# Gated cross-attention followed by an eight-expert gather-and-scatter feed-forward layer

A Trainium2 kernel in raw Bass, and a series of changes to it. Each change is traced through the code, then its result is given.

The kernel first runs attention over pairs of batch rows, storing updated and normalised rows, and then runs eight experts in turn. For each expert Pool gathers token rows and current sums from DRAM by index. The tensor engine forms the up products in PSUM, the scalar engine applies the gelu, the vector engine makes the low parts that the split products need, except expert 0's `w_lo`, which Pool makes, and the tensor engine accumulates the down products in four `ps_down` banks, one per tile. The vector engine adds the bias to the gathered sums, adds the scaled product, and Pool scatters the new rows back to `out`. Each engine has its own instruction stream; counting semaphores alone order the streams, and the waits are written as running totals over experts, steps and tiles.

## The inputs

The reference program's inputs, by name, type and shape:

~~~text
x: float32 [16, 128, 256]
ctx_1024: float32 [16, 128, 256]
L0_xattn_q_w: float32 [256, 256]
L0_xattn_k_w: float32 [256, 256]
L0_xattn_norm_w: float32 [256]
L0_xattn_gate_w: float32 [256, 256]
L0_xattn_gate_b: float32 [256]
L0_ffn_combine_weights: float32 [2048, 8]
L0_ffn_top_idx: int32 [512, 8]
L0_ffn_W1: float32 [8, 256, 1024]
L0_ffn_b1: float32 [8, 1024]
L0_ffn_W2: float32 [8, 1024, 256]
L0_ffn_b2: float32 [8, 256]
~~~

## The kernel

This version passes the check below. Parts that the changes do not touch are left out, as marked.

~~~python
import concourse.bass as bass
from concourse import mybir
from contextlib import ExitStack
def build_xattn_moe(nc, x_in, ctx_in, q_w, k_w, norm_w, gate_w, gate_b, comb_w, top_idx, W1, b1, W2, b2, out):
    F32, F32R, BF16, I32, U32 = (mybir.dt.float32, mybir.dt.float32r, mybir.dt.bfloat16,
                                 mybir.dt.int32, mybir.dt.uint32)
    ALU, ACT = mybir.AluOpType, mybir.ActivationFunctionType
    ds = bass.ds
    P = 128
    NB, S, H = x_in.shape
    N = NB * S
    KH = H // P
    NPAIR = NB // 2
    SCALE = float(H) ** -0.5
    C, NE = top_idx.shape
    FF = W1.shape[2]
    NF = FF // P
    NT = C // P
    ROW = H + NE
    LN_EPS, RMS_EPS = 1e-5, 1e-6
    PIECE = 512
    W1C = KH * FF
    WC = W1C + NF * H
    X_GROUPS = ((0, 2), (2, 4), (4, 10), (10, NB))
    IDX_PARTS = 8
    NCH = 4
    CH = WC // NCH
    DUP = 1024.0
    SKIP = 4096.0
    MASKED = -1e30
    LAST = 7
    NG = 4
    assert NPAIR == LAST + 1 and NE == LAST + 1
    ctx = ExitStack()
    with ctx:
        def sb(name, shape, dt=F32):
            return ctx.enter_context(nc.sbuf_tensor(name, shape, dt))
        def sem(name):
            return ctx.enter_context(nc.semaphore(name))
        rows_dram = nc.dram_tensor("token_rows", [N, ROW], F32, kind="Internal").ap()
# ... lines 41 to 112 left out
        banks = [ctx.enter_context(nc.psum_tensor(f"bank{i}", [P, 512], F32)) for i in range(8)]
        ps_hnT = banks[0][:, :].rearrange("p (k b t) -> p k b t", k=KH, b=2)
        ps_cT = banks[1][:, :].rearrange("p (k b t) -> p k b t", k=KH, b=2)
        ps_q = banks[2][:, :].rearrange("p (k t) -> p k t", k=KH)
        ps_log = [banks[3][:, 0:2 * S], banks[4][:, 0:2 * S]]
        ps_gate = banks[5][:, :].rearrange("p (b t) -> p b t", b=2)
        ps_pT = banks[6][:, :].rearrange("p (b j s) -> p b j s", b=2, j=2)
        ps_pv = banks[7][:, :].rearrange("p (b t) -> p b t", b=2)
        ps_up = banks[0:2]
        ps_xT = banks[2:4]
        ps_up_last = [banks[2], banks[1]]
        ps_down = [b[:, 0:H] for b in banks[4:8]]
        ps_xT0 = [[banks[2 + 4 * half + k][:, 0:C // 2] for k in range(KH)] for half in range(2)]
        x_in_s = [sem(f"x_loaded{g}") for g in range(4)]
        c_in_s = [sem(f"ctx_loaded{s}") for s in range(2)]
        wts_in = sem("qk_weights_loaded")
        gatew_in = sem("gate_weight_loaded")
        bc_in = sem("broadcasts_loaded")
        nwT_in = sem("norm_w_by_partition_loaded")
        bias_in = sem("bias_loaded")
# ... lines 133 to 139 left out
        seen_rdy = sem("seen_weights_ready")
        warm_rdy = sem("warm_up_operand_ready")
        setup_mm = sem("setup_products")
        setup_ev = sem("setup_evacuated")
        setup_lo = sem("setup_low_parts")
        idx_rdy = sem("idx_float_ready")
        st_x = sem("x_stats")
        pow_rdy = sem("x_pow_done")
        x_steps = sem("x_stats_steps")
        h_rdy = sem("h_ready")
        hn_rdy = sem("hn_ready")
        n_rdy = sem("normed_ready")
        hnT_mm = sem("hn_transposed")
        cT_mm = sem("context_transposed")
        hnT_lo_rdy = sem("hnT_low_part")
        nT_ev = sem("normedT_ready")
        cT_ev = sem("contextT_ready")
        q_mm = sem("query_product")
        q_ev = sem("qT_ready")
        log_mm = sem("logits_product")
        log_rdy = sem("masked_logits_max")
        neg_rdy = sem("neg_max_ready")
        exp_rdy = sem("exp_done")
        pT_mm = sem("probs_transposed")
        pT_ev = sem("probsT_ready")
        gate_mm = sem("gate_product")
        gate_rdy = sem("gate_logit_ready")
        tanh_rdy = sem("tanh_done")
        pv_mm = sem("values_product")
        last_steps = sem("last_pair_steps")
        ri_rdy = sem("inverse_sum_ready")
        diff_rdy = sem("diff_ready")
        mix_rdy = sem("mixed_ready")
        xh_rdy = sem("x_plus_h_ready")
        x2_rdy = sem("x2_ready")
        st2 = sem("x2_stats")
        ve_rdy = sem("x2_var_eps_ready")
        rstd_rdy = sem("x2_rstd_ready")
        shift_rdy = sem("x2_shift_ready")
        xn_rdy = sem("xn2_ready")
        x2_out = [sem(f"x2_stored{s}") for s in range(2)]
        xn_out = [sem(f"xn2_stored{s}") for s in range(2)]
        whi_rdy = sem("w_hi_ready")
        wlo0_rdy = sem("expert0_w_lo_ready")
        wlo_rdy = sem("w_lo_ready")
        xg_in = [sem(f"rows_gathered{s}") for s in range(2)]
        first_rows_in = [sem(f"first_rows_gathered{t}") for t in range(NT)]
        acc_in = [sem(f"sums_gathered{t}") for t in range(NT)]
        last_up_half = sem("last_up_first_half")
        scat = sem("sums_scattered")
        xT_mm = sem("rows_transposed")
        xhi_rdy = sem("x_hi_ready")
        xlo_rdy = sem("x_lo_ready")
        up_mm = sem("up_product")
        g_rdy = sem("gelu_done")
        last_g_half = sem("last_gelu_first_half")
        last_glo_half = sem("last_g_lo_first_half")
        glo_rdy = sem("g_lo_ready")
# ... lines 198 to 205 left out
        block = ctx.enter_context(nc.Block(no_gpsimd_drain=True))
        def take_waits(eng):
            eng.sem_inc(waits_taken, 1)
        def each_item(eng, body):
            body(0, 0, 0)
            with eng.Fori(0, 3) as i:
                body(2 * i + 1, 1, i)
                body(2 * i + 2, 0, i + 1)
            body(LAST, 1, 3)
        def each_pair(eng, body):
            body(0, 0, 0)
            with eng.Fori(0, 2) as i:
                body(2 * i + 1, 1, i)
                body(2 * i + 2, 0, i + 1)
            body(LAST - 2, 1, 2)
            body(LAST - 1, 0, 3)
            body(LAST, 1, 3)
        def has_second_next(pair):
            return not isinstance(pair, int) or pair + 2 < NPAIR
        def steps_of(e):
            if is_first(e):
                return [(0, 0), (1, 0), (0, 1), (1, 1)] + [(f, None) for f in range(2, NF)]
            return [(f, None) for f in range(NF)]
        def steps_before(e):
            return 0 if is_first(e) else NF * e + 2
        def steps_until(e):
            return NF * e + NF + 2
        def side_work(e, j):
            if is_first(e):
                return {0: None, 1: 0, 2: None, 3: 1}.get(j, j - 2)
            return j
        def step_slots(half):
            return slice(0, C) if half is None else slice(half * C // 2, (half + 1) * C // 2)
        def step_tiles(half):
            return range(NT) if half is None else range(half * NT // 2, (half + 1) * NT // 2)
        def x_parts_before(e):
            return 0 if is_first(e) else KH * e + KH
        def is_first(item):
            return isinstance(item, int) and item == 0
        def is_last(item):
            return isinstance(item, int) and item == LAST
        def w_chunk(e, c):
            if c < KH:
                return W1[ds(e, 1), c * P:(c + 1) * P, :].rearrange("e p f -> p (e f)")
            t = NF // (NCH - KH)
            return W2[ds(e, 1), (c - KH) * t * P:(c - KH + 1) * t * P, :].rearrange("e (f p) d -> p (e f) d", p=P)
        def w_chunk_dst(c):
            dst = w_raw[:, c * CH:(c + 1) * CH]
            return dst if c < KH else dst.rearrange("p (f d) -> p f d", d=H)
        @block.sync
        def _(sp):
            x_v = x_in.rearrange("b s h -> s b h")
            c_v = ctx_in.rearrange("b s h -> s b h")
            def row_broadcast(dst, vec):
                n = vec.shape[0]
                return sp.dma_start(dst, vec.rearrange("(a h) -> a h", a=1).broadcast_to([P, n]))
            def load_x(g, b0, b1_):
                sp.dma_start(x3[:, b0:b1_, :], x_v[:, b0:b1_, :]).then_inc(x_in_s[g], 16)
            def load_ctx(p):
                sp.dma_start(cnat[:, p % 2, :, :], c_v[:, 2 * p:2 * p + 2, :]).then_inc(c_in_s[p % 2], 16)
            def load_weight(n, w, loaded):
                sp.dma_start(wts[:, n, :, :], w.rearrange("(k p) h -> p k h", p=P)).then_inc(loaded, 16)
# ... lines 268 to 288 left out
            def load_lists(part):
                n = C * NE // IDX_PARTS
                row_broadcast(idx_rows[:, part * n:(part + 1) * n],
                              top_idx.rearrange("c e -> (c e)")[part * n:(part + 1) * n]).then_inc(idxrows_in, 16)
# ... lines 293 to 296 left out
            for r in range(NPAIR):
# ... lines 298 to 314 left out
                if r % 2 == 1:
                    sp.wait_ge(wlo0_rdy, r + 1)
                    sp.dma_start(w_chunk_dst(r // 2), w_chunk(1, r // 2)).then_inc(w_in[r // 2], 16)
            sp.wait_ge(pv_mm, NPAIR)
            row_broadcast(b2_bc, b2.rearrange("e h -> (e h)")).then_inc(b2_in, 16)
            with sp.Fori(2, NE) as e:
# ... lines 321 to 324 left out
        def _(pool):
# ... lines 326 to 329 left out
            g.memset(causal[:, :], 0.0).then_inc(consts, 1)
            pool.wait_ge(consts, 3)
            g.affine_select(out=ident[:, :], in_=ident[:, :], compare_op=ALU.not_equal, fill=1.0, base=0,
                            pattern=[[-1, P]], channel_multiplier=1).then_inc(ident_rdy, 1)
            g.affine_select(out=causal[:, 0:S], in_=causal[:, 0:S], compare_op=ALU.is_ge, fill=MASKED, base=0,
                            pattern=[[-1, S]], channel_multiplier=1).then_inc(ident_rdy, 1)
            def x_powers(b0, b1_, n):
                pool.wait_ge(st_x, n)
                g.tensor_tensor(pow_out[:, :, b0:b1_], pow_in[:, :, b0:b1_], half_neg[:, :, b0:b1_], ALU.pow)\
                    .then_inc(pow_rdy, 1)
            def normed_rows(p, s):
                pool.wait_ge(hn_rdy, 2 * p + 2)
                g.tensor_tensor(normed[:, s, :, :].rearrange("p b h -> p (b h)"),
                                hn[:, s, :, :].rearrange("p b h -> p (b h)"), norm_w_bc[:, :], ALU.mult)\
                    .then_inc(n_rdy, 1)
            x_powers(0, 2, 1)
            x_powers(2, 4, 2)
            pool.wait_ge(bc_in, 48)
            normed_rows(0, 0)
            def rstd(r, s):
                pool.wait_ge(ve_rdy, r + 1)
                g.tensor_tensor(rstd2[:, s, :], var_eps[:, s, :], half_neg[:, 0, 0:2], ALU.pow).then_inc(rstd_rdy, 1)
            def expert0_lo(p):
                pool.wait_ge(whi_rdy, p + 1)
                col = ds(p * PIECE, PIECE)
                g.tensor_tensor(w_lo[:, 0, col], w_raw[:, col], w_hi[:, 0, col].bitcast(F32), ALU.subtract)\
                    .then_inc(wlo0_rdy, 1)
            def attention(p, s, use):
                pool.wait_ge(h_rdy, 2 * p + 2)
                g.tensor_tensor(x_plus_h[:, s, :], x_all[:, ds(p * (2 * H), 2 * H)],
                                h[:, s, :, :].rearrange("p b h -> p (b h)"), ALU.add).then_inc(xh_rdy, 1)
# ... lines 361 to 363 left out
                if not is_last(p):
                    if not is_first(p):
                        pool.wait_ge(pv_mm, p)
                        take_waits(pool)
                    normed_rows(p + 1, 1 - s)
                if is_first(p):
# ... lines 370 to 375 left out
            def seen_tile(t):
                g.affine_select(out=seen[:, t, :], in_=seen[:, t, :], compare_op=ALU.is_ge, fill=DUP, base=-t,
                                pattern=[[1, C]], channel_multiplier=-NT).then_inc(seen_rdy, 1)
            pool.wait_ge(pv_mm, NPAIR)
            g.memset(seen, 1.0).then_inc(consts, 1)
            pool.wait_ge(consts, 4)
            for t in range(NT - 1):
                seen_tile(t)
# ... lines 384 to 386 left out
            idx = bass.IndirectOffsetOnAxis
            flat = out.rearrange("b s h -> (b s) h")
            def list_of(e, t):
                return idx(idx_all[:, t, e:e + 1].bitcast(U32), 0)
            def gather_rows(e, s):
                for t in range(NT):
                    g.indirect_dma_start(xg[:, s, t, :], None, rows_dram, list_of(e, t)).then_inc(xg_in[s], 16)
            def gather_sums(e):
                for t in range(NT):
                    g.indirect_dma_start(accg[:, t, :], None, flat, list_of(e, t)).then_inc(acc_in[t], 16)
            def scatter_sums(e):
                for t in range(NT):
                    pool.wait_ge(acc_in[t], 16 * e + 16)
                    take_waits(pool)
                for t in range(NT):
                    pool.wait_ge(new_rdy, NT * e + t + 1)
                    take_waits(pool)
                    g.indirect_dma_start(flat, idx(sidx[:, t:t + 1].bitcast(U32), 0), newrow[:, t, :], None,
                                         bounds_check=N - 1, oob_is_err=False).then_inc(scat, 16)
            pool.wait_ge(comb_in, 16)
            for s in range(2):
                pool.wait_ge(xn_out[s], 16 * (NPAIR // 2) + 16 + 16 * s)
                pool.wait_ge(x2_out[s], 16 * (NPAIR // 2) + 16)
            pool.wait_ge(idx_in, 16)
            for t in range(NT):
                g.indirect_dma_start(xg[:, 0, t, :], None, rows_dram, list_of(0, t)).then_inc(first_rows_in[t], 16)
            gather_rows(1, 1)
            def expert(e, s):
                if e > 0:
                    scatter_sums(e - 1)
                    pool.wait_ge(scat, 16 * NT * e)
                    take_waits(pool)
                gather_sums(e)
                if e + 2 < NE:
                    pool.wait_ge(fac_rdy, e + 1)
                    take_waits(pool)
                    gather_rows(e + 2, s)
            for e in range(NE):
                expert(e, e % 2)
            scatter_sums(LAST)
            pool.wait_ge(scat, 16 * NT * NE)
        @block.scalar
        def _(act):
# ... lines 430 to 433 left out
            def normed_transposed(p, s):
                for k in range(KH):
                    a.activation(keysT[:, s, :, k, 0:S], ps_hnT[:, k, :, :], ACT.Copy, scale=norm_wT[:, k:k + 1])\
                        .then_inc(nT_ev, 1)
            def hn_transposed(p, s):
                act.wait_ge(hnT_mm, p + 1)
                a.copy(hnT_hi[:, s, :, :], ps_hnT.rearrange("p k b t -> p k (b t)"))
            def query(p):
                act.wait_ge(q_mm, p + 1)
                a.copy(qT[:, :, :], ps_q).then_inc(q_ev, 1)
            def context_transposed(p, s):
                act.wait_ge(cT_mm, p + 1)
                a.copy(keysT[:, s, :, :, S:2 * S].rearrange("p b k t -> p k b t"), ps_cT).then_inc(cT_ev, 1)
            def M_high(m):
                act.wait_ge(setup_mm, m + 1)
                a.activation(M_hi[:, m, :], ps_log[m], ACT.Copy, scale=norm_wT[:, m:m + 1]).then_inc(setup_ev, 1)
            act.wait_ge(warm_rdy, 1)
            a.activation(rinv[:, :], junk[:, 0:2], ACT.Copy, scale=1.0)
            act.wait_ge(nwT_in, 16)
            M_high(0)
            hn_transposed(0, 0)
# ... lines 455 to 457 left out
            context_transposed(0, 0)
            act.wait_ge(setup_mm, 3)
            a.copy(gateT_hi[:, :, :], ps_gate).then_inc(setup_ev, 1)
            hn_transposed(1, 1)
            normed_transposed(1, 1)
            def normalised_x2(r, s, use):
                act.wait_ge(xn_out[s], 16 * use + 16)
                act.wait_ge(shift_rdy, r + 1)
                for b in range(2):
                    a.activation(xn2[:, s, b, :], x2[:, s, b, :], ACT.Identity, bias=shift2[:, s, b:b + 1],
                                 scale=rstd2[:, s, b:b + 1]).then_inc(xn_rdy, 1)
            def expert0_hi(p):
                col = ds(p * PIECE, PIECE)
                a.copy(w_hi[:, 0, col], w_raw[:, col]).then_inc(whi_rdy, 1)
            def attention(p, s, use):
                for b in range(2):
                    act.wait_ge(neg_rdy, 2 * p + b + 1)
                    a.activation(probs[:, b, :], probs[:, b, :], ACT.Exp, bias=neg_mx[:, b:b + 1], scale=SCALE,
                                 accum_out=rsum[:, b:b + 1]).then_inc(exp_rdy, 1)
                if has_second_next(p):
                    hn_transposed(p + 2, s)
                act.wait_ge(pT_mm, p + 1)
                a.copy(probsT, ps_pT).then_inc(pT_ev, 1)
                if has_second_next(p):
                    normed_transposed(p + 2, s)
                act.wait_ge(gate_rdy, 2 * p + 2)
                a.activation(gate_t, gate_t, ACT.Tanh, scale=0.5).then_inc(tanh_rdy, 1)
                if not is_last(p):
                    query(p + 1)
                    context_transposed(p + 1, 1 - s)
                if is_first(p):
                    for c in range(NCH):
                        act.wait_ge(w_in[c], 16)
                if not is_last(p):
                    expert0_hi(p)
# ... lines 493 to 496 left out
            expert0_hi(NPAIR - 1)
            act.wait_ge(setup_mm, 4)
            a.copy(biasT[:, :], banks[0][:, 0:NE * NF]).then_inc(setup_ev, 1)
            def x_hi_part(e, s):
                for k in range(KH):
                    act.wait_ge(xT_mm, x_parts_before(e) + k + 1)
                    a.copy(x_hi[:, s, k, :], ps_xT[k][:, :]).then_inc(xhi_rdy, 1)
            def first_x_hi(half):
                for k in range(KH):
                    act.wait_ge(xT_mm, KH * half + k + 1)
                    a.copy(x_hi[:, 0, k, step_slots(half)], ps_xT0[half][k]).then_inc(xhi_rdy, 1)
            a.activation(rinv[:, :], junk[:, 0:2], ACT.Gelu_apprx_tanh)
            first_x_hi(0)
            def expert(e, s, use):
                for j, (f, half) in enumerate(steps_of(e)):
                    c = step_slots(half)
                    bias = biasT[:, ds(e * NF + f, 1)]
                    if is_last(e) and j == NF - 1:
                        for part in range(2):
                            c = step_slots(part)
                            if part == 0:
                                act.wait_ge(last_up_half, 1)
                            else:
                                act.wait_ge(up_mm, steps_until(e))
                            a.activation(g32[:, f % NG, c], ps_up_last[part][:, c], ACT.Gelu_apprx_tanh, bias=bias)
                            a.activation(g_hi[f % NG][:, c], ps_up_last[part][:, c], ACT.Gelu_apprx_tanh, bias=bias)\
                                .then_inc(last_g_half if part == 0 else g_rdy, 1)
                        continue
                    act.wait_ge(up_mm, steps_before(e) + j + 1)
                    a.activation(g32[:, f % NG, c], ps_up[j % 2][:, c], ACT.Gelu_apprx_tanh, bias=bias)
                    a.activation(g_hi[f % NG][:, c], ps_up[j % 2][:, c], ACT.Gelu_apprx_tanh, bias=bias)\
                        .then_inc(g_rdy, 1)
                    if is_first(e) and j == 1:
                        first_x_hi(1)
                    part = side_work(e, j)
                    if part is not None and not is_last(e):
                        if part % 2 == 0:
                            act.wait_ge(w_in[part // 2], 16 * e + 32)
                        col = slice(part * PIECE, (part + 1) * PIECE)
                        a.copy(w_hi[:, 1 - s, col], w_raw[:, col]).then_inc(whi_rdy, 1)
                        if part == 4:
                            x_hi_part(e + 1, 1 - s)
            each_item(act, expert)
        @block.vector
        def _(dve):
# ... lines 542 to 552 left out
            def x_variances(b0, b1_):
                dve.wait_ge(x_steps, steps[0])
                v.tensor_scalar(pow_in[:, 0, b0:b1_], mv[:, b0:b1_, 1], LN_EPS, None, ALU.add)
                v.tensor_scalar(pow_in[:, 1, b0:b1_], mv[:, b0:b1_, 1], 1.0 + RMS_EPS, LN_EPS * RMS_EPS,
                                ALU.mult, ALU.add).then_inc(st_x, 1)
# ... lines 558 to 567 left out
            def hn_rows(p, s):
                for b in range(2):
                    v.tensor_scalar(hn[:, s, b, :], x_all[:, ds((2 * p + b) * H, H)], mvf[:, ds(4 * p + 2 * b, 1)],
                                    pow_out[:, 1, ds(2 * p + b, 1)], ALU.subtract, ALU.mult).then_inc(hn_rdy, 1)
            def h_rows(p, s, reused=True):
                if reused:
                    dve.wait_ge(xh_rdy, p - 1)
                    dve.wait_ge(diff_rdy, 2 * p - 2)
                for b in range(2):
                    v.tensor_scalar(h[:, s, b, :], x_all[:, ds((2 * p + b) * H, H)], mvf[:, ds(4 * p + 2 * b, 1)],
                                    pow_out[:, 0, ds(2 * p + b, 1)], ALU.subtract, ALU.mult).then_inc(h_rdy, 1)
            def M_low(m):
                dve.wait_ge(setup_ev, m + 1)
                v.scalar_tensor_tensor(M_lo[:, m, :], ps_log[m], norm_wT[:, m:m + 1], M_hi[:, m, :].bitcast(F32),
                                       ALU.mult, ALU.subtract).then_inc(setup_lo, 1)
            def hnT_low(p, s):
                dve.wait_ge(nT_ev, 2 * p + 2)
                v.tensor_tensor(hnT_lo[:, s, :, :], ps_hnT.rearrange("p k b t -> p k (b t)"),
                                hnT_hi[:, s, :, :].bitcast(F32), ALU.subtract).then_inc(hnT_lo_rdy, 1)
# ... lines 587 to 608 left out
            def finish_diff(p, s):
                for b in range(2):
                    if b == 0:
                        dve.wait_ge(pv_mm, p + 1)
                        dve.wait_ge(ri_rdy, p + 1)
                    v.scalar_tensor_tensor(diff[:, b, :], ps_pv[:, b, :], rinv[:, b:b + 1], h[:, s, b, :],
                                           ALU.mult, ALU.subtract).then_inc(diff_rdy, 1)
            def mix(p):
                dve.wait_ge(tanh_rdy, p + 1)
                dve.wait_ge(diff_rdy, 2 * p + 2)
                d = diff[:, :, :].rearrange("p b h -> p (b h)")
                v.scalar_tensor_tensor(d, gate_t, 1.0, d, ALU.add, ALU.mult).then_inc(mix_rdy, 1)
# ... lines 621 to 627 left out
            def stats2(p, s):
                dve.wait_ge(x2_rdy, p + 1)
                for b in range(2):
                    v.bn_stats(bn6b[:, b, :], x2[:, s, b, :]).then_inc(st2, 1)
# ... lines 632 to 638 left out
            def shift(r, s):
                dve.wait_ge(rstd_rdy, r + 1)
                v.scalar_tensor_tensor(shift2[:, s, :], mv2[:, s, :, 0], -1.0, rstd2[:, s, :], ALU.mult, ALU.mult)\
                    .then_inc(shift_rdy, 1)
            def attention(p, s, use):
# ... lines 644 to 657 left out
                for b in range(2):
                    dve.wait_ge(log_rdy, 2 * p + b + 1)
                    v.tensor_scalar(neg_mx[:, b:b + 1], mx[:, b:b + 1], -SCALE, None, ALU.mult).then_inc(neg_rdy, 1)
                if not is_first(p):
                    mix(p - 1)
# ... lines 663 to 702 left out
            def last_pair_diff(b):
                v.scalar_tensor_tensor(diff[:, b, :], ps_pv[:, b, :], rinv[:, b:b + 1], h[:, last_s, b, :],
                                       ALU.mult, ALU.subtract).then_inc(last_steps, 1)
            dve.wait_ge(mix_rdy, NPAIR - 1)
            dve.wait_ge(ri_rdy, NPAIR)
            dve.wait_ge(pv_mm, NPAIR)
            last_pair_diff(0)
            last_pair_diff(1)
            shift(NPAIR - 2, 1 - last_s)
            dve.wait_ge(tanh_rdy, NPAIR)
            for b in range(2):
                dve.wait_ge(last_steps, b + 1)
                v.scalar_tensor_tensor(diff[:, b, :], gate_t[:, b * H:(b + 1) * H], 1.0, diff[:, b, :],
                                       ALU.add, ALU.mult).then_inc(last_steps, 1)
            dve.wait_ge(xh_rdy, NPAIR)
            dve.wait_ge(x2_out[last_s], 16 * (NPAIR // 2))
            for b in range(2):
                dve.wait_ge(last_steps, b + 3)
                x2_half = v.scalar_tensor_tensor(x2[:, last_s, b, :], diff[:, b, :], 0.5,
                                                 x_plus_h[:, last_s, b * H:(b + 1) * H], ALU.mult, ALU.add)
                x2_half.then_inc(last_steps if b == 0 else x2_rdy, 1)
            for b in range(2):
                if b == 0:
                    dve.wait_ge(last_steps, 5)
                else:
                    dve.wait_ge(x2_rdy, NPAIR)
                v.bn_stats(bn6b[:, b, :], x2[:, last_s, b, :]).then_inc(st2, 1)
            aggr2(NPAIR - 1, last_s)
            shift(NPAIR - 1, last_s)
            def first_x_lo(half):
                for k in range(KH):
                    c = step_slots(half)
                    dve.wait_ge(xhi_rdy, KH * half + k + 1)
                    v.tensor_tensor(x_lo[:, 0, k, c], ps_xT0[half][k], x_hi[:, 0, k, c].bitcast(F32), ALU.subtract)\
                        .then_inc(xlo_rdy, 1)
            first_x_lo(0)
            def x_lo_part(e, s):
                for k in range(KH):
                    dve.wait_ge(xhi_rdy, x_parts_before(e) + k + 1)
                    v.tensor_tensor(x_lo[:, s, k, :], ps_xT[k][:, :], x_hi[:, s, k, :].bitcast(F32), ALU.subtract)\
                        .then_inc(xlo_rdy, 1)
            def add_bias(e, tiles):
                dve.wait_ge(fac_rdy, e + 1)
                for t in tiles:
                    dve.wait_ge(acc_in[t], 16 * e + 16)
                    v.scalar_tensor_tensor(accg[:, t, :], b2_bc[:, ds(e * H, H)], factor[:, t:t + 1], accg[:, t, :],
                                           ALU.mult, ALU.add).then_inc(accb_rdy, 1)
            def new_sums(e, tiles):
                for t in tiles:
                    dve.wait_ge(accb_rdy, NT * e + t + 1)
                    dve.wait_ge(out_mm, NT * e + t + 1)
                    v.scalar_tensor_tensor(newrow[:, t, :], ps_down[t], factor[:, t:t + 1],
                                           accg[:, t, :], ALU.mult, ALU.add).then_inc(new_rdy, 1)
            TOTALS_AT = (1, 2, 3, 4)
            rows_by_expert = idx_rows[:, :].rearrange("p (c e) -> p e c", e=NE)
            def slot_total(e, t):
                v.scalar_tensor_tensor(junk[:, :], rows_by_expert[:, ds(e, 1), :].rearrange("p a c -> p (a c)"),
                                       idx_f[:, ds(t * NE + e, 1)], seen[:, t, :], ALU.is_equal, ALU.mult,
                                       accum_out=total[:, t:t + 1]).then_inc(tot_rdy, 1)
            def expert(e, s, use):
                for j, (f, half) in enumerate(steps_of(e)):
                    c = step_slots(half)
                    if j == 1 and not is_first(e):
                        new_sums(e - 1, range(NT))
                    if is_last(e) and j == NF - 1:
                        for part in range(2):
                            c = step_slots(part)
                            if part == 0:
                                dve.wait_ge(last_g_half, 1)
                            else:
                                dve.wait_ge(g_rdy, steps_until(e))
                            v.tensor_tensor(g_lo[f % NG][:, c], g32[:, f % NG, c], g_hi[f % NG][:, c].bitcast(F32),
                                            ALU.subtract).then_inc(last_glo_half if part == 0 else glo_rdy, 1)
                        continue
                    dve.wait_ge(g_rdy, steps_before(e) + j + 1)
                    v.tensor_tensor(g_lo[f % NG][:, c], g32[:, f % NG, c], g_hi[f % NG][:, c].bitcast(F32), ALU.subtract)\
                        .then_inc(glo_rdy, 1)
                    if is_first(e) and j == 1:
                        first_x_lo(1)
                    part = side_work(e, j)
                    if part is None:
                        continue
                    if not is_last(e):
                        col = slice(part * PIECE, (part + 1) * PIECE)
                        dve.wait_ge(whi_rdy, 8 * e + 8 + part + 1)
                        v.tensor_tensor(w_lo[:, 1 - s, col], w_raw[:, col], w_hi[:, 1 - s, col].bitcast(F32),
                                        ALU.subtract).then_inc(wlo_rdy, 1)
                        if part == 5:
                            x_lo_part(e + 1, 1 - s)
                    if part in TOTALS_AT:
                        n = TOTALS_AT.index(part)
                        if is_first(e) and n == 0:
                            dve.wait_ge(idxrows_in, 16 * IDX_PARTS)
                            dve.wait_ge(idx_rdy, 1)
                            dve.wait_ge(seen_rdy, NT)
                        if not is_first(e):
                            dve.wait_ge(tot_rdy, NT * e + n)
                        elif n:
                            dve.wait_ge(tot_rdy, n)
                        slot_total(e, n)
                    if part == NF - 3:
                        dve.wait_ge(tot_rdy, NT * e + NT)
                        v.tensor_tensor(factor[:, :], total[:, :],
                                        xg[:, s, :, ds(e + H, 1)].rearrange("p t a -> p (t a)"), ALU.mult)\
                            .then_inc(fac_rdy, 1)
                        v.tensor_scalar(skip_f[:, :], total[:, :], DUP, SKIP, ALU.is_ge, ALU.mult).then_inc(skip_rdy, 1)
                        dve.wait_ge(skip_rdy, e + 1)
                        if not is_first(e):
                            dve.wait_ge(scat, 16 * NT * e)
                        v.tensor_tensor(sidx[:, :], skip_f[:, :],
                                        idx_f[:, :].rearrange("p (t e) -> p t e", e=NE)[:, :, ds(e, 1)]
                                        .rearrange("p t a -> p (t a)"), ALU.add).then_inc(sidx_rdy, 1)
                        if is_first(e):
                            dve.wait_ge(b2_in, 16)
                    if is_last(e) and part == NF - 2:
                        add_bias(e, range(1))
                    if part >= NF - 2 and not is_last(e):
                        add_bias(e, range(NT // 2) if part == NF - 2 else range(NT // 2, NT))
            each_item(dve, expert)
            dve.wait_ge(sidx_rdy, NE)
            for t in range(NT):
                new_sums(LAST, range(t, t + 1))
                if t + 1 < NT:
                    add_bias(LAST, range(t + 1, t + 2))
        @block.tensor
        def _(pe):
            t_ = nc.tensor
            def keep_warm(n):
                for _ in range(n):
                    t_.matmul(banks[5][:, :], junk[:, 0:P], junk[:, :], start=True, stop=True)
            pe.wait_ge(warm_rdy, 1)
            keep_warm(9)
            pe.wait_ge(wts_in, 32)
            pe.wait_ge(ident_rdy, 2)
            def M_rows(m):
                for k in range(KH):
                    last = t_.matmul(ps_log[m], wts[:, 0, k, m * P:(m + 1) * P], wts[:, 1, k, :],
                                     start=(k == 0), stop=(k == KH - 1))
                last.then_inc(setup_mm, 1)
            def hn_transposes(p, s):
                pe.wait_ge(hn_rdy, 2 * p + 2)
                if not is_first(p):
                    pe.wait_ge(hnT_lo_rdy, p)
                for k in range(KH):
                    for b in range(2):
                        last = t_.transpose(ps_hnT[:, k, b, :], hn[:, s, b, k * P:(k + 1) * P], ident[:, :])
                last.then_inc(hnT_mm, 1)
            def three_passes(dst, lhs_hi, lhs_lo, rhs_hi, rhs_lo, first, last_one):
                t_.matmul(dst, lhs_hi, rhs_hi, start=first, stop=False)
                t_.matmul(dst, lhs_hi, rhs_lo, start=False, stop=False)
                return t_.matmul(dst, lhs_lo, rhs_hi, start=False, stop=last_one)
            def context_transposes(p, s, use):
                pe.wait_ge(c_in_s[s], 16 * use + 16)
                for k in range(KH):
                    for b in range(2):
                        last = t_.transpose(ps_cT[:, k, b, :], cnat[:, s, b, k * P:(k + 1) * P], ident[:, :])
                last.then_inc(cT_mm, 1)
# ... lines 860 to 921 left out
            pe.wait_ge(bias_in, 16)
            t_.transpose(banks[0][:, 0:NE * NF], bias_rows[:, :], ident[0:NE * NF, 0:NE * NF]).then_inc(setup_mm, 1)
            def rows_transposed(e, s, rounds):
                pe.wait_ge(xg_in[s], 16 * NT * rounds)
                pe.wait_ge(xlo_rdy, x_parts_before(e))
                for k in range(KH):
                    for t in range(NT):
                        last = t_.transpose(ps_xT[k][:, t * P:(t + 1) * P], xg[:, s, t, k * P:(k + 1) * P], ident[:, :])
                    last.then_inc(xT_mm, 1)
            def w_lo_wait(e, pieces):
                if is_first(e):
                    pe.wait_ge(wlo0_rdy, pieces)
                else:
                    pe.wait_ge(wlo_rdy, 8 * e - 8 + pieces)
            def up(e, s, j):
                f, half = steps_of(e)[j]
                cols = step_slots(half)
                if not (is_first(e) and j < 2):
                    pe.wait_ge(g_rdy, steps_before(e) + j - 1)
                dst = ps_up[j % 2][:, cols]
                if f == 0:
                    w_lo_wait(e, 4)
                    for k in range(KH):
                        c = slice(k * FF, k * FF + P)
                        pe.wait_ge(xhi_rdy, x_parts_before(e) + KH * (half or 0) + k + 1)
                        t_.matmul(dst, w_hi[:, s, c], x_hi[:, s, k, cols], start=(k == 0), stop=False)
                        t_.matmul(dst, w_lo[:, s, c], x_hi[:, s, k, cols], start=False, stop=False)
                    for k in range(KH):
                        pe.wait_ge(xlo_rdy, x_parts_before(e) + KH * (half or 0) + k + 1)
                        last = t_.matmul(dst, w_hi[:, s, k * FF:k * FF + P], x_lo[:, s, k, cols], start=False,
                                         stop=(k == KH - 1))
                    last.then_inc(up_mm, 1)
                    return
                if is_last(e) and j == NF - 1:
                    for part in range(2):
                        cols = step_slots(part)
                        for k in range(KH):
                            c = slice(k * FF + f * P, k * FF + (f + 1) * P)
                            last = three_passes(ps_up_last[part][:, cols], w_hi[:, s, c], w_lo[:, s, c],
                                                x_hi[:, s, k, cols], x_lo[:, s, k, cols], k == 0, k == KH - 1)
                        last.then_inc(last_up_half if part == 0 else up_mm, 1)
                    return
                for k in range(KH):
                    c = slice(k * FF + f * P, k * FF + (f + 1) * P)
                    last = three_passes(dst, w_hi[:, s, c], w_lo[:, s, c], x_hi[:, s, k, cols], x_lo[:, s, k, cols],
                                        k == 0, k == KH - 1)
                last.then_inc(up_mm, 1)
            def last_downs(s):
                for t in range(NT):
                    for f in range(NF - 3, NF):
                        if f < NF - 1:
                            pe.wait_ge(glo_rdy, steps_before(LAST) + f + 1)
                        elif t < NT // 2:
                            pe.wait_ge(last_glo_half, 1)
                        else:
                            pe.wait_ge(glo_rdy, steps_until(LAST))
                        g = slice(t * P, (t + 1) * P)
                        c = slice(W1C + f * H, W1C + (f + 1) * H)
                        last = three_passes(ps_down[t], g_hi[f % NG][:, g], g_lo[f % NG][:, g], w_hi[:, s, c],
                                            w_lo[:, s, c], False, f == NF - 1)
                    last.then_inc(out_mm, 1)
            def down(e, s, j):
                f, half = steps_of(e)[j]
                if f == 0:
                    w_lo_wait(e, 8)
                pe.wait_ge(glo_rdy, steps_before(e) + j + 1 if j >= 0 else steps_until(e) + j + 1)
                for t in step_tiles(half):
                    if f == 0 and not is_first(e):
                        pe.wait_ge(new_rdy, NT * e - NT + t + 1)
                    g = slice(t * P, (t + 1) * P)
                    c = slice(W1C + f * H, W1C + (f + 1) * H)
                    last = three_passes(ps_down[t], g_hi[f % NG][:, g], g_lo[f % NG][:, g], w_hi[:, s, c],
                                        w_lo[:, s, c], f == 0, f == NF - 1)
                    if f == NF - 1:
                        last.then_inc(out_mm, 1)
            for s in range(2):
                pe.wait_ge(xn_out[s], 16 * (NPAIR // 2) + 16 + 16 * s)
            keep_warm(8)
            for t in range(NT):
# ... lines 1001 to 1011 left out
            def expert(e, s, use):
                if is_first(e):
                    down(e, s, 0)
                    up(e, s, 2)
                else:
                    up(e, s, 0)
                    down(e - 1, 1 - s, -2)
                    up(e, s, 1)
                    down(e - 1, 1 - s, -1)
                    up(e, s, 2)
                    down(e, s, 0)
                for j in range(3, len(steps_of(e))):
                    if side_work(e, j) == 4 and not is_last(e):
                        rows_transposed(e + 1, 1 - s, use + 1)
                    up(e, s, j)
                    if not (is_last(e) and j == NF - 1):
                        down(e, s, j - 2)
            each_item(pe, expert)
            last_downs(1)
_INS = ['x', 'ctx_1024', 'L0_xattn_q_w', 'L0_xattn_k_w', 'L0_xattn_norm_w', 'L0_xattn_gate_w', 'L0_xattn_gate_b',
        'L0_ffn_combine_weights', 'L0_ffn_top_idx', 'L0_ffn_W1', 'L0_ffn_b1', 'L0_ffn_W2', 'L0_ffn_b2']
def kernel(**inputs):
    import numpy as _np
    import concourse.bacc as _bacc
    from concourse import mybir as _mybir
    from concourse.bass_utils import run_bass_kernel_spmd as _run
    nc = _bacc.Bacc("TRN2", target_bir_lowering=False, num_devices=1)
    arrays, args = {}, []
    for name in _INS:
        a = _np.ascontiguousarray(inputs[name])
        arrays[f"in_{name}_dram"] = a
        args.append(nc.dram_tensor(f"in_{name}_dram", a.shape, _mybir.dt.from_np(a.dtype), kind="ExternalInput").ap())
    args.append(nc.dram_tensor("out_0_dram", inputs["x"].shape, _mybir.dt.float32, kind="ExternalOutput").ap())
    build_xattn_moe(nc, *args)
    r = _run(nc, [arrays], core_ids=[0])
    return r.results[0]["out_0_dram"]
~~~

## The check

Each version is built for the chip and then run in the instruction-level simulator with its race detector on. The run must end, and the outputs must be finite and agree with the reference within bounds. A version can fail by a data race (a PSUM bank conflict among them), a semaphore race, a deadlock, NaN or inf, wrong values, a read of memory that it has not written, or a refusal by the build. The simulator fills memory that was never written with NaN and refuses most reads of bytes that still belong to an earlier tile.

## Change 1, to the kernel above

~~~diff
--- before.py
+++ after.py
@@ -984,8 +984,14 @@
                 f, half = steps_of(e)[j]
                 if f == 0:
                     w_lo_wait(e, 8)
-                pe.wait_ge(glo_rdy, steps_before(e) + j + 1 if j >= 0 else steps_until(e) + j + 1)
+                by_halves = is_last(e) and j == -1
+                if by_halves:
+                    pe.wait_ge(last_glo_half, 1)
+                else:
+                    pe.wait_ge(glo_rdy, steps_before(e) + j + 1 if j >= 0 else steps_until(e) + j + 1)
                 for t in step_tiles(half):
+                    if by_halves and t == NT // 2:
+                        pe.wait_ge(glo_rdy, steps_until(e))
                     if f == 0 and not is_first(e):
                         pe.wait_ge(new_rdy, NT * e - NT + t + 1)
                     g = slice(t * P, (t + 1) * P)
@@ -1024,10 +1030,10 @@
                     if side_work(e, j) == 4 and not is_last(e):
                         rows_transposed(e + 1, 1 - s, use + 1)
                     up(e, s, j)
-                    if not (is_last(e) and j == NF - 1):
-                        down(e, s, j - 2)
+                    down(e, s, j - 2)
             each_item(pe, expert)
-            last_downs(1)
+            down(LAST, 1, -2)
+            down(LAST, 1, -1)
 _INS = ['x', 'ctx_1024', 'L0_xattn_q_w', 'L0_xattn_k_w', 'L0_xattn_norm_w', 'L0_xattn_gate_w', 'L0_xattn_gate_b',
         'L0_ffn_combine_weights', 'L0_ffn_top_idx', 'L0_ffn_W1', 'L0_ffn_b1', 'L0_ffn_W2', 'L0_ffn_b2']
 def kernel(**inputs):
~~~

The change drops the call to last_downs and runs the last expert's final down products through down, with a by_halves wait for the last step. Two things are to be checked: whether each tile of the last step reads g_hi and g_lo only after its half is written, and whether every ps_down bank accumulates each f exactly once before out_mm is raised.

In the last step the scalar engine writes half 0 of `g32` and `g_hi` and raises `last_g_half`. The vector engine waits for that, writes `g_lo` and raises `last_glo_half`. Half 1 ends in `glo_rdy` at 66: ten steps for expert 0 and eight for each of seven others. `down(LAST, 1, -1)` waits for `last_glo_half` before tiles 0 and 1, whose columns lie in half 0, and for 66 at `t == NT // 2`, before tiles 2 and 3. `down(LAST, 1, -2)` waits for 65, which step 6 gives. Every read stands behind its own half.

For the products, `down(e, s, 0)` precedes the loop, `j - 2` then runs 1 to 5, and the two final calls add 6 and 7. Each `f` enters each bank once. Only `f == 0` passes a true first flag, and each tile owns one bank of `banks[4:8]`. `out_mm` rises per tile at `f == NF - 1`, from 28 to 32, as `new_sums` expects. Matmuls complete in program order (the Trainium skill, "TensorE: Matmul & The Clock Gate"), so that increment covers every earlier `f`.

Verdict: it passes the check.

Result: the version passed the check.

## Change 2, to the kernel above

~~~diff
--- before.py
+++ after.py
@@ -396,9 +396,6 @@
                     g.indirect_dma_start(accg[:, t, :], None, flat, list_of(e, t)).then_inc(acc_in[t], 16)
             def scatter_sums(e):
                 for t in range(NT):
-                    pool.wait_ge(acc_in[t], 16 * e + 16)
-                    take_waits(pool)
-                for t in range(NT):
                     pool.wait_ge(new_rdy, NT * e + t + 1)
                     take_waits(pool)
                     g.indirect_dma_start(flat, idx(sidx[:, t:t + 1].bitcast(U32), 0), newrow[:, t, :], None,
@@ -745,12 +742,14 @@
                 dve.wait_ge(fac_rdy, e + 1)
                 for t in tiles:
                     dve.wait_ge(acc_in[t], 16 * e + 16)
+                    take_waits(dve)
                     v.scalar_tensor_tensor(accg[:, t, :], b2_bc[:, ds(e * H, H)], factor[:, t:t + 1], accg[:, t, :],
                                            ALU.mult, ALU.add).then_inc(accb_rdy, 1)
             def new_sums(e, tiles):
                 for t in tiles:
                     dve.wait_ge(accb_rdy, NT * e + t + 1)
                     dve.wait_ge(out_mm, NT * e + t + 1)
+                    take_waits(dve)
                     v.scalar_tensor_tensor(newrow[:, t, :], ps_down[t], factor[:, t:t + 1],
                                            accg[:, t, :], ALU.mult, ALU.add).then_inc(new_rdy, 1)
             TOTALS_AT = (1, 2, 3, 4)
~~~

The change removes Pool's waits on acc_in from scatter_sums and adds take_waits(dve) after the waits in add_bias and new_sums. Two things are to be checked: whether each acc_in[t] is raised for a new expert only after the vector engine's wait for the previous one, and whether all gathers of gather_sums(e) have finished reading out before scatter_sums(e) first writes it, LAST included.

`gather_sums(e)` adds 16 to each `acc_in[t]`. In Pool's stream it follows `scatter_sums(e - 1)`, which waits for `new_rdy` up to `4 * e`. The vector engine raises that in `new_sums(e - 1, range(NT))`, issued after `add_bias` for `e - 1` has waited on all four semaphores. No count rises early, for `LAST` either.

For experts 0 to 6 the same order puts all four gathers before the first scatter. For `LAST`, `add_bias(e, range(1))` waits for only one of the four, `acc_in[0]` at 128. The final loop then runs `new_sums` on tile 0 and raises `new_rdy` to 29 before the next `add_bias` waits for `acc_in[1]` at 128. Pool wakes at 29 and scatters into `flat`, knowing `acc_in[1]` only at 112, from expert 6. The gather for tile 1 still counts as reading `out`, and sharing a queue does not order DMAs across the 16 SDMA engines (the Trainium skill, "DMA: Bandwidth & Descriptors"). This is a data race. The stored sums would be right even so, since `skip_f` drops the store of any slot repeating an earlier slot's row.

Verdict: it fails with a data race.

Result: the version failed with a data race.

~~~text
RaceCondition: Single-core race (core 0)
WRITE(out_0_dram) without proper synchronization with prior op READ(out_0_dram) that updates sums_gathered1 to 128, but this WRITE only waited on sums_gathered1 >= 112. Both are SDMA packets (numbered per (queue, engine) ring, over the whole run, in the order their producers registered them): prior is packet #89 on SWDGE queue 0 (qPoolDynamic) engine 12; current is packet #92 on SWDGE queue 0 (qPoolDynamic) engine 1: different SDMA engines of one queue, and nothing but a waited semaphore orders packets across engines. Remedy: wait the earlier DMA's semaphore before issuing the later one, or ke [cut]
[cut]
~~~

## Change 3, on top of change 1

~~~diff
--- before.py
+++ after.py
@@ -120,7 +120,6 @@
         ps_pv = banks[7][:, :].rearrange("p (b t) -> p b t", b=2)
         ps_up = banks[0:2]
         ps_xT = banks[2:4]
-        ps_up_last = [banks[2], banks[1]]
         ps_down = [b[:, 0:H] for b in banks[4:8]]
         ps_xT0 = [[banks[2 + 4 * half + k][:, 0:C // 2] for k in range(KH)] for half in range(2)]
         x_in_s = [sem(f"x_loaded{g}") for g in range(4)]
@@ -184,8 +183,7 @@
         wlo_rdy = sem("w_lo_ready")
         xg_in = [sem(f"rows_gathered{s}") for s in range(2)]
         first_rows_in = [sem(f"first_rows_gathered{t}") for t in range(NT)]
-        acc_in = [sem(f"sums_gathered{t}") for t in range(NT)]
-        last_up_half = sem("last_up_first_half")
+        acc_in = sem("sums_gathered")
         scat = sem("sums_scattered")
         xT_mm = sem("rows_transposed")
         xhi_rdy = sem("x_hi_ready")
@@ -393,11 +391,8 @@
                     g.indirect_dma_start(xg[:, s, t, :], None, rows_dram, list_of(e, t)).then_inc(xg_in[s], 16)
             def gather_sums(e):
                 for t in range(NT):
-                    g.indirect_dma_start(accg[:, t, :], None, flat, list_of(e, t)).then_inc(acc_in[t], 16)
+                    g.indirect_dma_start(accg[:, t, :], None, flat, list_of(e, t)).then_inc(acc_in, 16)
             def scatter_sums(e):
-                for t in range(NT):
-                    pool.wait_ge(acc_in[t], 16 * e + 16)
-                    take_waits(pool)
                 for t in range(NT):
                     pool.wait_ge(new_rdy, NT * e + t + 1)
                     take_waits(pool)
@@ -510,19 +505,15 @@
             def expert(e, s, use):
                 for j, (f, half) in enumerate(steps_of(e)):
                     c = step_slots(half)
+                    act.wait_ge(up_mm, steps_before(e) + j + 1)
                     bias = biasT[:, ds(e * NF + f, 1)]
                     if is_last(e) and j == NF - 1:
                         for part in range(2):
                             c = step_slots(part)
-                            if part == 0:
-                                act.wait_ge(last_up_half, 1)
-                            else:
-                                act.wait_ge(up_mm, steps_until(e))
-                            a.activation(g32[:, f % NG, c], ps_up_last[part][:, c], ACT.Gelu_apprx_tanh, bias=bias)
-                            a.activation(g_hi[f % NG][:, c], ps_up_last[part][:, c], ACT.Gelu_apprx_tanh, bias=bias)\
+                            a.activation(g32[:, f % NG, c], ps_up[j % 2][:, c], ACT.Gelu_apprx_tanh, bias=bias)
+                            a.activation(g_hi[f % NG][:, c], ps_up[j % 2][:, c], ACT.Gelu_apprx_tanh, bias=bias)\
                                 .then_inc(last_g_half if part == 0 else g_rdy, 1)
                         continue
-                    act.wait_ge(up_mm, steps_before(e) + j + 1)
                     a.activation(g32[:, f % NG, c], ps_up[j % 2][:, c], ACT.Gelu_apprx_tanh, bias=bias)
                     a.activation(g_hi[f % NG][:, c], ps_up[j % 2][:, c], ACT.Gelu_apprx_tanh, bias=bias)\
                         .then_inc(g_rdy, 1)
@@ -742,14 +733,14 @@
                     v.tensor_tensor(x_lo[:, s, k, :], ps_xT[k][:, :], x_hi[:, s, k, :].bitcast(F32), ALU.subtract)\
                         .then_inc(xlo_rdy, 1)
             def add_bias(e, tiles):
+                dve.wait_ge(acc_in, 16 * NT * (e + 1))
                 dve.wait_ge(fac_rdy, e + 1)
                 for t in tiles:
-                    dve.wait_ge(acc_in[t], 16 * e + 16)
                     v.scalar_tensor_tensor(accg[:, t, :], b2_bc[:, ds(e * H, H)], factor[:, t:t + 1], accg[:, t, :],
                                            ALU.mult, ALU.add).then_inc(accb_rdy, 1)
             def new_sums(e, tiles):
+                dve.wait_ge(accb_rdy, NT * e + NT)
                 for t in tiles:
-                    dve.wait_ge(accb_rdy, NT * e + t + 1)
                     dve.wait_ge(out_mm, NT * e + t + 1)
                     v.scalar_tensor_tensor(newrow[:, t, :], ps_down[t], factor[:, t:t + 1],
                                            accg[:, t, :], ALU.mult, ALU.add).then_inc(new_rdy, 1)
@@ -814,16 +805,13 @@
                                         .rearrange("p t a -> p (t a)"), ALU.add).then_inc(sidx_rdy, 1)
                         if is_first(e):
                             dve.wait_ge(b2_in, 16)
-                    if is_last(e) and part == NF - 2:
-                        add_bias(e, range(1))
+                        if is_last(e):
+                            add_bias(e, range(NT))
                     if part >= NF - 2 and not is_last(e):
                         add_bias(e, range(NT // 2) if part == NF - 2 else range(NT // 2, NT))
             each_item(dve, expert)
             dve.wait_ge(sidx_rdy, NE)
-            for t in range(NT):
-                new_sums(LAST, range(t, t + 1))
-                if t + 1 < NT:
-                    add_bias(LAST, range(t + 1, t + 2))
+            new_sums(LAST, range(NT))
         @block.tensor
         def _(pe):
             t_ = nc.tensor
@@ -951,15 +939,6 @@
                         last = t_.matmul(dst, w_hi[:, s, k * FF:k * FF + P], x_lo[:, s, k, cols], start=False,
                                          stop=(k == KH - 1))
                     last.then_inc(up_mm, 1)
-                    return
-                if is_last(e) and j == NF - 1:
-                    for part in range(2):
-                        cols = step_slots(part)
-                        for k in range(KH):
-                            c = slice(k * FF + f * P, k * FF + (f + 1) * P)
-                            last = three_passes(ps_up_last[part][:, cols], w_hi[:, s, c], w_lo[:, s, c],
-                                                x_hi[:, s, k, cols], x_lo[:, s, k, cols], k == 0, k == KH - 1)
-                        last.then_inc(last_up_half if part == 0 else up_mm, 1)
                     return
                 for k in range(KH):
                     c = slice(k * FF + f * P, k * FF + (f + 1) * P)
~~~

The change merges acc_in into one semaphore, removes Pool's waits on it, adds the last expert's bias in one call, and computes its final up step whole in ps_up. Two things are to be checked: whether all of an expert's gathers land before add_bias reads accg and scatter_sums writes out, and whether the final up step overwrites its ps_up bank only after its earlier readers finish.

Each of the four gathers of expert `e` adds 16 to the one `acc_in`, for a total of 64 × (e + 1), and `add_bias` waits for that whole total. `gather_sums(e + 1)` stands behind `scatter_sums(e)` in Pool's stream, so no later gather can fill the count. `new_sums` waits for `accb_rdy` at `NT * e + NT`, all four bias additions, before it raises any `new_rdy`; Pool's scatter waits for `new_rdy` and so follows every gather. For `LAST` the one call brings `accb_rdy` from 28 to 32, and the tail runs `new_sums(LAST, range(NT))` with no further `add_bias`. The wait for 512 can end: Pool reaches `gather_sums(LAST)` after `new_rdy` at 28, raised at `j == 1`.

The final up step has `j` = 7 and writes `ps_up[1]`. It first waits for `g_rdy` at 58 + 6 = 64, raised by the second activation of step 5, the bank's previous reader. One `up_mm` increment then makes 66, which the scalar engine's moved wait requires before reading either half. `last_g_half` and `g_rdy` still release the vector engine by halves, so `down` keeps both its signals.

Verdict: it passes the check.

Result: the version passed the check.
